# A change to a kernel

A Trainium2 kernel in raw Bass. Each change is traced through the code before it is run; then its result is given, and at the end why.

## The inputs

From the reference program:

~~~python
kernel_name = 'mk_xattn_ffn_d1_seqx_r2_58cb96'
~~~

The reference program's inputs, by name, type and shape:

~~~text
x: float32 [2, 2048, 512]
ctx_768: float32 [2, 77, 384]
L0_xattn_Wq: float32 [512, 512]
L0_xattn_bq: float32 [512]
L0_xattn_Wk: float32 [384, 512]
L0_xattn_bk: float32 [512]
L0_xattn_Wv: float32 [384, 512]
L0_xattn_bv: float32 [512]
L0_xattn_Wo: float32 [512, 512]
L0_xattn_bo: float32 [512]
L0_ffn_U1: float32 [512, 128]
L0_ffn_V1: float32 [128, 2048]
L0_ffn_b1: float32 [2048]
L0_ffn_U2: float32 [2048, 128]
L0_ffn_V2: float32 [128, 512]
L0_ffn_b2: float32 [512]
~~~

## The kernel

This version passes the check below. Parts that the changes do not touch are left out, as marked.

~~~python
import concourse.bass as bass
from concourse import mybir
from contextlib import ExitStack
F32 = mybir.dt.float32
F32R = mybir.dt.float32r
ALU = mybir.AluOpType
ACT = mybir.ActivationFunctionType
AX = mybir.AxisListType
P = 128
B, S, D = 2, 2048, 512
KV, CKV = 77, 384
H = 16
DH = D // H
GH = P // DH
G = H // GH
GW = GH * KV
HKV = H * KV
NCH = -(-HKV // P)
KD = D // P
KC = CKV // P
R, FF = 128, 2048
NFF = FF // P
EPS = 1e-5
CLAMP = 10000.0
SCALE = DH ** -0.5
PIECES = [(h, c) for h in range(H) for c in range(NCH) if c * P < (h + 1) * KV and (c + 1) * P > h * KV]
def head_at(q):
    return (q % G) * GH + q // G
NP = len(PIECES)
TA = 256
NA = B * S // TA
TPB = S // P
TB = 512
UB = TB // P
NB = B * S // TB
def num(j, b, d=0):
    return 2 * j + (b + d)
def there(total, j, b, d):
    return not isinstance(j, int) or 0 <= 2 * j + b + d < total
def shift(j, b, d):
    return j + (b + d) // 2, (b + d) % 2
def is_block(n, j, b):
    return isinstance(j, int) and 2 * j + b == n
def until(eng, sem, value):
    if not isinstance(value, int) or value > 0:
        eng.wait_ge(sem, value)
def pairs(total, body):
    for j in range(total // 2 + 1):
        body(j)
def xattn_ffn(nc, x, ctx_t, wq, wk, wv, wo, bias_cols, bv, bo, u1, v1, u2, v2, b2, out):
    x_t = x.rearrange("b (t p) d -> (b t) p d", p=P)
    y_dram = nc.dram_tensor("y_between", [B * S, D], F32).ap()
# ... lines 53 to 56 left out
    with stack:
        def sb(name, shape, dt=F32):
            return stack.enter_context(nc.sbuf_tensor(name, shape, dt))
        def sem(name):
            return stack.enter_context(nc.semaphore(name))
# ... lines 62 to 82 left out
        ss = sb("ss", [P, 4 * NCH * P])
        sc = ss[:, :].rearrange("p (s w) -> p s w", s=4)
        hg = ss[:, 0:4 * TB].rearrange("p (s t) -> p s t", s=4)
        fw = sb("fw", [P, 2 * FF + KD * R + D])
        z = sb("z", [P, 2, D])
        pt = sb("pt", [P, NCH, TA])
        vrows = sb("vrows", [P, B, NP, DH])
        wq_f = [ss[:, h * KD * D // 2:(h + 1) * KD * D // 2].rearrange("p (k n) -> p k n", k=KD) for h in range(2)]
        wv_f = ss[:, KD * D:KD * D + KC * D].rearrange("p (k n) -> p k n", k=KC)
# ... lines 92 to 120 left out
        bank = [stack.enter_context(nc.psum_tensor(f"bank{i}", [P, 512], F32)) for i in range(4, 8)]
        ps_s = stack.enter_context(nc.psum_tensor("ps_s", [P, 4, 512], F32))
# ... lines 123 to 129 left out
        y_out = [sem(f"y_out{i}") for i in range(4)]
        in_wk, in_wv, in_wo, in_ctx = (sem(n) for n in ("in_wk", "in_wv", "in_wo", "in_ctx"))
        in_wq = [sem(f"in_wq{i}") for i in range(2)]
        in_bias, in_bv, in_bo, in_b2 = (sem(n) for n in ("in_bias", "in_bv", "in_bo", "in_b2"))
        in_ffn, v_placed = sem("in_ffn"), sem("v_placed")
        const_ready, zeroed = sem("const_ready"), sem("zeroed")
        k_full, v_full, k_copied, v_copied = (sem(n) for n in ("k_full", "v_full", "k_copied", "v_copied"))
        wq_hi, wq_lo, wq_lo_pool, wo_hi, wo_lo, pad_zero = (
            sem(n) for n in ("wq_hi", "wq_lo", "wq_lo_pool", "wo_hi", "wo_lo", "pad_zero"))
        stats_done, mv_done, var_done, rstd_done, z_done = (
            sem(n) for n in ("stats_done", "mv_done", "var_done", "rstd_done", "z_done"))
# ... lines 141 to 159 left out
        PASSES = ((0, 0), (0, 1), (1, 0))
        def tile_row(j, b, u):
            return 2 * j + (b * TPB + u)
        def piece_rows(h, c):
            first, end = max(h * KV, c * P), min((h + 1) * KV, (c + 1) * P)
            return first - c * P, first - h * KV, end - first
        block = stack.enter_context(nc.Block())
        wq_half = lambda w, half: w[:, :, half * D // 2:(half + 1) * D // 2]
        TURNS, DOWNS = (4, 6, 8, 10), (5, 7, 9, 11)
        ADDS, STATS, NORMS = (1, 5, 9, 13), (5, 7, 9, 10), (12, 13, 14, 15)
        EARLY = 4
        def final(j, b, c):
            return is_block(NB - 1, j, b) and c == NFF - 1
        def early(j, b, c):
            return is_block(0, j, b) and c < EARLY
        @block.sync
        def _(sp):
            def held(value):
                return value if isinstance(value, int) else sp.snap(value)
            def load_x(j, b):
                jj, bb = j, b
                for u in range(2):
                    k = 2 * bb + u
                    row = held(tile_row(jj, bb, u))
                    until(sp, z_done, 2 * (2 * jj + bb - 2) + u + 1)
                    sp.dma_start(xa[:, k, :], x_t[row, :, :]).then_inc(in_x[k], 16)
# ... lines 186 to 190 left out
            load_x(0, 1)
            sp.dma_start(wv_f, wv).then_inc(in_wv, 16)
            sp.dma_start(wo_f, wo).then_inc(in_wo, 16)
            load_x(1, 0)
            load_x(1, 1)
            sp.wait_ge(v_copied, 2)
            sp.wait_ge(zeroed, 1)
            for q, (h, c) in enumerate(PIECES):
                p0, kv0, n = piece_rows(h, c)
                sp.dma_start(vrows[p0:p0 + n, :, q, :],
                             v_f[kv0:kv0 + n, :, head_at(h) * DH:(head_at(h) + 1) * DH]).then_inc(v_placed, 16)
                if q == NP // 2:
                    load_x(2, 0)
            def load_ffn():
                sp.wait_ge(k_full, 1)
                sp.dma_start(v1_f, v1).then_inc(in_ffn, 16)
                sp.dma_start(u2_f, u2).then_inc(in_ffn, 16)
                sp.dma_start(u1_f, u1).then_inc(in_ffn, 16)
                sp.dma_start(v2_f, v2).then_inc(in_ffn, 16)
            def load_y(j, b):
                until(sp, outs[b], 16 * UB * (j - 1))
                if is_block(2, j, b):
                    sp.wait_ge(ffn_lo[3], 1)
                sp.dma_start(y_of(j, b), y_b[j + b * (S // TB), :, :, :]).then_inc(in_y[b], 16)
            def body(j):
                for b in range(2):
                    if is_block(0, j, b):
                        sp.wait_ge(wo_lo, 1)
                    if is_block(3, j, b):
                        load_ffn()
                    if there(NA, j, b, 3) and not (is_block(0, j, b) or is_block(1, j, b)):
                        load_x(*shift(j, b, 3))
                    if is_block(NA - 2, j, b):
                        for k in range(2):
                            sp.wait_ge(y_out[k], 16 * (TB // TA))
                        sp.wait_ge(z_done, 2 * NA)
                        load_y(0, 0)
                    if is_block(NA, j, b):
                        for k in range(2, 4):
                            sp.wait_ge(y_out[k], 16 * (TB // TA))
                        sp.wait_ge(ffn_lo[1], 1)
                        load_y(0, 1)
                    if there(NA, j, b, -2):
                        for u in range(2):
                            k = 2 * b + u
                            row = held(tile_row(j - 1, b, u))
                            sp.wait_ge(y_done, 2 * num(j, b, -2) + u + 1)
                            sp.dma_start(y_t[row, :, :], xb[:, k, :]).then_inc(y_out[k], 16)
                    if there(NA, j, b, 0):
                        for u in range(2):
                            k = 2 * b + u
                            row = held(tile_row(j, b, u))
                            until(sp, y_out[k], 16 * j)
                            sp.dma_start(xb[:, k, :], x_t[row, :, :]).then_inc(in_xb[k], 16)
            pairs(NA, body)
            for k in range(4):
                sp.wait_ge(y_out[k], 16 * (NA // 2))
            def body2(j):
                for b in range(2):
                    if there(NB, j, b, 2):
                        load_y(j + 1, b)
                    if there(NB, j, b, -1):
                        jj, bb = shift(j, b, -1)
                        for t in range(UB):
                            row = UB * jj + (bb * TPB + t)
                            sp.wait_ge(o2_done, UB * num(j, b, -1) + t + 1)
                            sp.dma_start(out_t[row, :, :], y_of(jj, bb)[:, t, :])\
                              .then_inc(outs[bb], 16)
            for j in range(NB // 2 + 1):
                body2(j)
            for b in range(2):
                sp.wait_ge(outs[b], 16 * UB * (NB // 2))
        @block.gpsimd
        def _(pool):
            pool.memset(ident[:, :], 0.0).then_inc(const_ready, 1)
            pool.memset(mhalf[:, :], -0.5).then_inc(const_ready, 1)
            pool.memset(eps_c[:, :], EPS).then_inc(const_ready, 1)
            pool.wait_ge(const_ready, 3)
            pool.affine_select(out=ident[:, :], in_=ident[:, :], compare_op=ALU.not_equal, fill=1.0,
                               base=0, pattern=[[-1, P]], channel_multiplier=1).then_inc(const_ready, 1)
            def rstd_of(j, b):
                n = 2 * j + b
                pool.wait_ge(mv_done, 2 * n + 2)
                until(pool, z_done, 2 * n - 2)
                pool.tensor_tensor(var_e[:, 2 * b:2 * b + 2], mv[:, 2 * b:2 * b + 2, 1], eps_c[:, 0:2],
                                   ALU.add).then_inc(var_done, 1)
                pool.wait_ge(var_done, n + 1)
                pool.tensor_tensor(rstd[:, 2 * b:2 * b + 2], var_e[:, 2 * b:2 * b + 2], mhalf[:, 0:2],
                                   ALU.pow).then_inc(rstd_done, 1)
            rstd_of(0, 0)
            pool.memset(vrows[:, :, :, :], 0.0).then_inc(zeroed, 1)
            pool.wait_ge(wq_hi, 2)
            pool.tensor_tensor(wq_half(wq_r[:, 1, :, :], 1), wq_f[1],
                               wq_half(wq_r[:, 0, :, :], 1).bitcast(F32), ALU.subtract).then_inc(wq_lo_pool, 1)
            rstd_of(0, 1)
            pool.wait_ge(wo_hi, 1)
            pool.tensor_tensor(wo_r[:, 1, :, :], wo_f, wo_r[:, 0, :, :].bitcast(F32),
                               ALU.subtract).then_inc(wo_lo, 1)
            def heads(t, k):
                return t[:, k, 0:HKV].rearrange("p (h w) -> p h w", h=H)
            def subtract_max(j, b, u):
                k = 2 * b + u
                pool.wait_ge(s_max, 2 * num(j, b) + u + 1)
                pool.tensor_tensor(heads(sc, k), heads(sc, k),
                                   smax[:, k, :].unsqueeze(2).broadcast_to([P, H, KV]),
                                   ALU.subtract).then_inc(s_sub, 1)
            def normalise(j, b, u):
                k = 2 * b + u
                pool.wait_ge(s_rec, 2 * num(j, b) + u + 1)
                pool.tensor_tensor(heads(sc, k), heads(sc, k),
                                   rsum[:, k, :].unsqueeze(2).broadcast_to([P, H, KV]),
                                   ALU.mult).then_inc(s_norm, 1)
            def x_plus_bo(j, b, u):
                k = 2 * b + u
                if is_block(0, j, b) and u == 0:
                    pool.wait_ge(in_bo, 16)
                pool.wait_ge(in_xb[k], 16 * (j + 1))
                pool.tensor_tensor(xb[:, k, :], xb[:, k, :], bias_row[:, :], ALU.add).then_inc(xb_done, 1)
            def rstd2_of(j, b):
                n = 2 * j + b
                pool.wait_ge(mv2, UB * (n + 1))
                until(pool, z2_done, UB * n)
                pool.tensor_tensor(var_b[:, :, 0], mv_b[:, :, 1], eps_c[:, :], ALU.add).then_inc(var2, 1)
                pool.wait_ge(var2, n + 1)
                pool.tensor_tensor(rstd_b[:, :, 0], var_b[:, :, 0], mhalf[:, :], ALU.pow).then_inc(rstd2, 1)
            def body(j):
                for b in range(2):
                    if there(NA, j, b, -1):
                        normalise(*shift(j, b, -1), 1)
                    if is_block(1, j, b):
                        rstd_of(1, 1)
                    if there(NA, j, b, 0):
                        subtract_max(j, b, 0)
                    if is_block(NA - 1, j, b):
                        rstd2_of(0, 0)
                    if there(NA, j, b, -1):
                        x_plus_bo(*shift(j, b, -1), 0)
                        x_plus_bo(*shift(j, b, -1), 1)
                    if is_block(0, j, b):
                        rstd_of(1, 0)
                        normalise(0, 0, 0)
                    if there(NA, j, b, 0):
                        subtract_max(j, b, 1)
                        if not is_block(0, j, b):
                            normalise(j, b, 0)
                    if there(NA, j, b, 3) and not is_block(0, j, b):
                        rstd_of(*shift(j, b, 3))
            pairs(NA, body)
            def y_plus_b2(j, b, t):
                if is_block(0, j, b) and t == 0:
                    pool.wait_ge(in_b2, 16)
                pool.wait_ge(z2_done, UB * (2 * j + b) + t + 1)
                y = y_of(j, b)[:, t, :]
                pool.tensor_tensor(y, y, bias_row[:, :], ALU.add).then_inc(yb_done, 1)
            rstd2_of(0, 1)
            def body2(j):
                for b in range(2):
                    for c in range(NFF):
                        if c % 2 and there(NB, j, b, 0) and not final(j, b, c):
                            pool.wait_ge(h_hi_odd, 8 * num(j, b) + c // 2 + 1)
                            pool.tensor_tensor(hs[:, c % 4, 1, :], hg[:, c % 4, :],
                                               hs[:, c % 4, 0, :].bitcast(F32), ALU.subtract)\
                                .then_inc(h_lo_odd, 1)
                        if c == 11 and there(NB, j, b, 2):
                            rstd2_of(j + 1, b)
                        if c in ADDS and there(NB, j, b, 0):
                            y_plus_b2(j, b, ADDS.index(c))
            for j in range(NB // 2 + 1):
                body2(j)
        @block.scalar
        def _(act):
            act.dma_start(bias_c[:, :], bias_cols).then_inc(in_bias, 16)
            def turned_z(j, b):
                n = 2 * j + b
                for u in range(2):
                    bk_ = z_bank(j, b, u)
                    act.wait_ge(zt_full, 2 * n + u + 1)
                    act.activation(zt[:, 0, :, u * P:(u + 1) * P],
                                   bk_[:, :].rearrange("p (k t) -> p k t", k=KD), ACT.Copy).then_inc(zt_hi, 1)
            def q_copy(j, b, half):
                n = 2 * j + b
                act.wait_ge(q_full, 2 * n + half + 1)
                for i in range(2):
                    g = 2 * half + i
                    last = act.activation(qt[:, b, g, :], B4[:, i * TA:(i + 1) * TA], ACT.Identity,
                                          bias=bq_c[:, g:g + 1])
                last.then_inc(q_done, 1)
            for half in range(2):
                act.wait_ge(in_wq[half], 16)
# ... lines 380 to 389 left out
            def copy_probs(j, b, u, parts):
                s = 2 * (2 * j + b) + u
                for part in parts:
                    c0, bk_ = 4 * part, (B5, B6, B5)[part]
                    nch = min(4, NCH - c0)
                    act.wait_ge(pt_full, 3 * s + (part + 1))
                    act.activation(pt[:, c0:c0 + nch, u * P:(u + 1) * P],
                                   bk_[:, 0:nch * P].rearrange("p (c t) -> p c t", c=nch),
                                   ACT.Copy).then_inc(pt_copied, 1)
            def exponent(j, b, u):
                k = 2 * b + u
                act.wait_ge(s_sub, 2 * num(j, b) + u + 1)
                act.activation(sc[:, k, 0:HKV], sc[:, k, 0:HKV], ACT.Exp).then_inc(s_exp, 1)
            def heads_high(j, b):
                n = 2 * j + b
                for half, bk_ in ((0, B5), (1, B6)):
                    act.wait_ge(pv_full, 2 * n + half + 1)
                    act.activation(ot[:, 0, 2 * half:2 * half + 2, :],
                                   bk_[:, :].rearrange("p (g t) -> p g t", g=2), ACT.Copy).then_inc(ot_hi, 1)
            def ffn_high(i):
                hi, src = ((u1_r[:, 0, :, :], u1_f), (v1_r[:, 0, :], v1_f), (v2_r[:, 0, :], v2_f),
                           (u2_r[:, 0, :, :], u2_f))[i]
                act.activation(hi, src, ACT.Copy).then_inc(ffn_hi[i], 1)
            def turned_z2(j, b, t):
                act.wait_ge(z2t_full, UB * (2 * j + b) + t + 1)
                act.activation(z2t[:, 0, :, t * P:(t + 1) * P],
                               z2_bank(j, b, t).rearrange("p (k t) -> p k t", k=KD),
                               ACT.Copy).then_inc(z2t_hi, 1)
            def p1_high(j, b):
                act.wait_ge(p1_full, 2 * j + b + 1)
                act.activation(p1t[:, b, 0, :], p1_bank(j, b)[:, :], ACT.Copy).then_inc(p1_hi, 1)
# ... lines 421 to 464 left out
            def gelu(j, b, c):
                n = NFF * num(j, b) + c
                act.wait_ge(h_full, n + 1)
                if not isinstance(j, int) or n >= 4:
                    if c % 2:
                        act.wait_ge(h_lo_odd, 8 * num(j, b) + (c + 1) // 2 - 2)
                    else:
                        act.wait_ge(h_lo, 8 * num(j, b) + c // 2 - 1)
                act.activation(hg[:, c % 4, :], ps_s[:, c % 4, :], ACT.Gelu_apprx_tanh,
                               bias=b1_c[:, c:c + 1]).then_inc(h_gelu, 1)
            pairs(NA, body)
            def q2_high(j, b):
                act.wait_ge(u2_done, NFF * (2 * j + b + 1))
                act.activation(q2t[:, 0, :], (B4, B5)[b][:, :], ACT.Copy).then_inc(q2_hi, 1)
            def body2(j):
                for b in range(2):
                    for c in range(NFF):
                        if there(NB, j, b, 0):
                            n = NFF * num(j, b) + c
                            if not early(j, b, c):
                                gelu(j, b, c)
                            if c % 2:
                                if not isinstance(j, int) or n >= 4:
                                    act.wait_ge(u2_done, n - 3)
                                act.wait_ge(h_gelu, n + 1)
                                act.activation(hs[:, c % 4, 0, :], hg[:, c % 4, :], ACT.Copy)\
                                   .then_inc(h_hi_odd, 1)
                        if c == 3 and there(NB, j, b, -1):
                            q2_high(*shift(j, b, -1))
                        if c in TURNS and there(NB, j, b, 1):
                            turned_z2(*shift(j, b, 1), TURNS.index(c))
                        if c == 13 and there(NB, j, b, 1):
                            p1_high(*shift(j, b, 1))
            for j in range(NB // 2 + 1):
                body2(j)
        @block.vector
        def _(dve):
            def norm_stats(j, b, u):
                k = 2 * b + u
                n = 2 * (2 * j + b) + u
                dve.wait_ge(in_x[k], 16 * (j + 1))
                until(dve, z_done, n - 3)
                dve.bn_stats(stats[:, k, :], xa[:, k, :]).then_inc(stats_done, 1)
                dve.wait_ge(stats_done, n + 1)
                dve.memset(stall[:, :], 0.0)
                dve.bn_aggr(mv[:, k, :], stats[:, k, :]).then_inc(mv_done, 1)
            def norm_z(j, b):
                n = 2 * j + b
                dve.wait_ge(rstd_done, n + 1)
                for u in range(2):
                    k = 2 * b + u
                    until(dve, zt_full, 2 * n + u - 1)
                    dve.tensor_scalar(z[:, u, :], xa[:, k, :], mv[:, k, 0:1], rstd[:, k:k + 1],
                                      ALU.subtract, ALU.mult).then_inc(z_done, 1)
            def turned_z(j, b):
                n = 2 * j + b
                for u in range(2):
                    bk_ = z_bank(j, b, u)
                    dve.wait_ge(zt_hi, 2 * n + u + 1)
                    dve.tensor_tensor(zt[:, 1, :, u * P:(u + 1) * P],
                                      bk_[:, :].rearrange("p (k t) -> p k t", k=KD),
                                      zt[:, 0, :, u * P:(u + 1) * P].bitcast(F32),
                                      ALU.subtract).then_inc(zt_lo, 1)
            def v_sum(b):
                dve.wait_ge(v_full, b + 1)
                dve.tensor_tensor(v_f[:, b, :], (B5, B7)[b][0:KV, :], bias_row[0:KV, :],
                                  ALU.add).then_inc(v_copied, 1)
            norm_stats(0, 0, 0)
            norm_stats(0, 0, 1)
            norm_z(0, 0)
            dve.wait_ge(wq_hi, 1)
            dve.tensor_tensor(wq_half(wq_r[:, 1, :, :], 0), wq_f[0],
                              wq_half(wq_r[:, 0, :, :], 0).bitcast(F32), ALU.subtract).then_inc(wq_lo, 1)
            turned_z(0, 0)
            dve.wait_ge(k_full, 1)
            dve.wait_ge(in_bias, 16)
            for g in range(G):
                src = ps_s[:, g // 3, (g % 3) * B * KV:(g % 3 + 1) * B * KV]
                last = dve.tensor_scalar(kt[:, g, :, :].rearrange("p b w -> p (b w)"), src,
                                         bk_c[:, g:g + 1], SCALE, ALU.add, ALU.mult)
            last.then_inc(k_copied, 1)
            norm_stats(0, 1, 0)
            norm_stats(0, 1, 1)
            norm_z(0, 1)
            dve.wait_ge(in_bv, 16)
            v_sum(0)
            v_sum(1)
            for k in range(4):
                last = dve.memset(sc[:, k, HKV:], 0.0)
            last.then_inc(pad_zero, 1)
            turned_z(0, 1)
            def clip(j, b, u):
                k, s = 2 * b + u, 2 * (2 * j + b) + u
                dve.wait_ge(s_full, s + 1)
                until(dve, pt_full, 3 * (s - 3))
                dve.tensor_scalar(sc[:, k, 0:HKV].rearrange("p (g w) -> p g w", g=G), ps_s[:, :, 0:GW],
                                  CLAMP, -CLAMP, ALU.min, ALU.max).then_inc(s_clip, 1)
            def heads(k):
                return sc[:, k, 0:HKV].rearrange("p (h w) -> p h w", h=H)
            def maxima(j, b, u):
                k, s = 2 * b + u, 2 * (2 * j + b) + u
                dve.wait_ge(s_clip, s + 1)
                dve.tensor_reduce(smax[:, k, :], heads(k), AX.X, ALU.max).then_inc(s_max, 1)
            def sums(j, b, u):
                k, s = 2 * b + u, 2 * (2 * j + b) + u
                dve.wait_ge(s_exp, s + 1)
                dve.tensor_reduce(ssum[:, k, :], heads(k), AX.X, ALU.add).then_inc(s_sum, 1)
                dve.wait_ge(s_sum, s + 1)
                dve.reciprocal(rsum[:, k, :], ssum[:, k, :]).then_inc(s_rec, 1)
            def heads_low(j, b):
                n = 2 * j + b
                for half, bk_ in ((0, B5), (1, B6)):
                    dve.wait_ge(ot_hi, 2 * n + half + 1)
                    dve.tensor_tensor(ot[:, 1, 2 * half:2 * half + 2, :],
                                      bk_[:, :].rearrange("p (g t) -> p g t", g=2),
                                      ot[:, 0, 2 * half:2 * half + 2, :].bitcast(F32),
                                      ALU.subtract).then_inc(ot_lo, 1)
            def y_sum(j, b, u):
                k, s = 2 * b + u, 2 * (2 * j + b) + u
                dve.wait_ge(o_full, s + 1)
                dve.wait_ge(xb_done, s + 1)
                dve.tensor_tensor(xb[:, k, :], B7[:, :], xb[:, k, :], ALU.add).then_inc(y_done, 1)
            def ffn_low(i):
                dve.wait_ge(ffn_hi[i], 1)
                lo, src, hi = ((u1_r[:, 1, :, :], u1_f, u1_r[:, 0, :, :]), (v1_r[:, 1, :], v1_f, v1_r[:, 0, :]),
                               (v2_r[:, 1, :], v2_f, v2_r[:, 0, :]), (u2_r[:, 1, :, :], u2_f, u2_r[:, 0, :, :]))[i]
                dve.tensor_tensor(lo, src, hi.bitcast(F32), ALU.subtract).then_inc(ffn_lo[i], 1)
            def norm_stats2(j, b, t):
                n = UB * (2 * j + b) + t
                dve.wait_ge(in_y[b], 16 * (j + 1))
                dve.bn_stats(stats_b[:, t, :], y_of(j, b)[:, t, :]).then_inc(stats2, 1)
                dve.wait_ge(stats2, n + 1)
                dve.memset(stall[:, :], 0.0)
                dve.bn_aggr(mv_b[:, t, :], stats_b[:, t, :]).then_inc(mv2, 1)
            def norm_z2(j, b, t):
                n = 2 * j + b
                dve.wait_ge(rstd2, n + 1)
                until(dve, z2t_full, UB * (n - 1) + t + 1)
                dve.tensor_scalar(z2[:, t, :], y_of(j, b)[:, t, :], mv_b[:, t, 0:1], rstd_b[:, t, :],
                                  ALU.subtract, ALU.mult).then_inc(z2_done, 1)
            def turned_z2(j, b, t):
                dve.wait_ge(z2t_hi, UB * (2 * j + b) + t + 1)
                dve.tensor_tensor(z2t[:, 1, :, t * P:(t + 1) * P],
                                  z2_bank(j, b, t).rearrange("p (k t) -> p k t", k=KD),
                                  z2t[:, 0, :, t * P:(t + 1) * P].bitcast(F32),
                                  ALU.subtract).then_inc(z2t_lo, 1)
            def p1_low(j, b):
                dve.wait_ge(p1_hi, 2 * j + b + 1)
                dve.tensor_tensor(p1t[:, b, 1, :], p1_bank(j, b)[:, :], p1t[:, b, 0, :].bitcast(F32),
                                  ALU.subtract).then_inc(p1_lo, 1)
            def h_split(j, b, c):
                n = NFF * num(j, b) + c
                dve.wait_ge(h_gelu, n + 1)
                if not isinstance(j, int) or n >= 4:
                    dve.wait_ge(u2_done, n - 3)
                dve.tensor_copy(hs[:, c % 4, 0, :], hg[:, c % 4, :]).then_inc(h_hi, 1)
                dve.wait_ge(h_hi, 8 * num(j, b) + c // 2 + 1)
                dve.tensor_tensor(hs[:, c % 4, 1, :], hg[:, c % 4, :],
                                  hs[:, c % 4, 0, :].bitcast(F32), ALU.subtract).then_inc(h_lo, 1)
            def first_blocks():
                clip(0, 0, 0)
                maxima(0, 0, 0)
                norm_stats(1, 0, 0)
                norm_stats(1, 0, 1)
                clip(0, 0, 1)
                norm_z(1, 0)
                sums(0, 0, 0)
                maxima(0, 0, 1)
                turned_z(1, 0)
                clip(0, 1, 0)
                norm_stats(1, 1, 0)
                sums(0, 0, 1)
                maxima(0, 1, 0)
                norm_stats(1, 1, 1)
                clip(0, 1, 1)
                norm_z(1, 1)
                maxima(0, 1, 1)
                sums(0, 1, 0)
                turned_z(1, 1)
                norm_stats(2, 0, 0)
                norm_stats(2, 0, 1)
                sums(0, 1, 1)
                heads_low(0, 0)
            def body(j):
                if isinstance(j, int) and j == 0:
                    first_blocks()
                    return
                for b in range(2):
                    here, before = there(NA, j, b, 0), there(NA, j, b, -1)
                    for u in range(2):
                        if here:
                            clip(j, b, u)
                            maxima(j, b, u)
                        if u == 0 and is_block(NA - 1, j, b):
                            norm_stats2(0, 0, 2)
                            norm_stats2(0, 0, 3)
                            ffn_low(0)
                        if u == 1 and is_block(NA - 1, j, b):
                            for t in range(UB):
                                norm_z2(0, 0, t)
                        if u == 1 and here:
                            sums(j, b, 0)
                        if u == 0 and there(NA, j, b, 2):
                            norm_z(j + 1, b)
                        if is_block(NA, j, b) and u == 0:
                            ffn_low(1)
                            p1_low(0, 0)
                            ffn_low(2)
                        if there(NA, j, b, -2):
                            y_sum(j - 1, b, u)
                        if is_block(NA, j, b) and u == 0:
                            ffn_low(3)
                        if is_block(NA + 1, j, b) and u == 0:
                            h_split(0, 0, 2)
                        if is_block(NA - 2, j, b):
                            norm_stats2(0, 0, u)
                        if there(NA, j, b, 3):
                            norm_stats(*shift(j, b, 3), u)
                    if there(NA, j, b, 2):
                        turned_z(j + 1, b)
                    if is_block(NA - 1, j, b):
                        turned_z2(0, 0, 0)
                        turned_z2(0, 0, 1)
                    if here and not is_block(NA - 1, j, b):
                        sums(j, b, 1)
                    if is_block(NA, j, b):
                        norm_stats2(0, 1, 0)
                        norm_stats2(0, 1, 1)
                    if before:
                        heads_low(*shift(j, b, -1))
                    if is_block(NA - 1, j, b):
                        turned_z2(0, 0, 2)
                        turned_z2(0, 0, 3)
                        sums(j, b, 1)
                    if is_block(NA, j, b):
                        norm_stats2(0, 1, 2)
                        norm_stats2(0, 1, 3)
                        h_split(0, 0, 0)
            pairs(NA, body)
            def q2_low(j, b):
                dve.wait_ge(q2_hi, 2 * j + b + 1)
                dve.tensor_tensor(q2t[:, 1, :], (B4, B5)[b][:, :], q2t[:, 0, :].bitcast(F32),
                                  ALU.subtract).then_inc(q2_lo, 1)
            def out_sum(j, b, t):
                n = UB * (2 * j + b) + t
                dve.wait_ge(o2_full, n + 1)
                dve.wait_ge(yb_done, n + 1)
                y = y_of(j, b)[:, t, :]
                dve.tensor_tensor(y, o2_bank(j, b, t), y, ALU.add).then_inc(o2_done, 1)
# ... lines 714 to 741 left out
        def _(pe):
            def product(ps, lhs, rhs, first=True, last=True):
                for i, (a, c) in enumerate(PASSES):
                    mm = pe.matmul(ps, lhs(a), rhs(c), start=first and i == 0,
                                   stop=last and i == len(PASSES) - 1)
                return mm
            def turn_z(j, b):
                n = 2 * j + b
                for u in range(2):
                    bk_ = z_bank(j, b, u)
                    pe.wait_ge(z_done, 2 * n + u + 1)
                    if u == 0:
                        if isinstance(j, int) and n < 3:
                            until(pe, zt_lo, 2 * n - 1)
                        else:
                            pe.wait_ge(pt_copied, 6 * n - 13)
                    elif is_block(2, j, b):
                        pe.wait_ge(v_copied, 2)
                    elif is_block(3, j, b):
                        pe.wait_ge(zt_lo, 2 * n)
                    else:
                        until(pe, q_done, 2 * n)
                    for k in range(KD):
                        last = pe.transpose(bk_[:, k * P:(k + 1) * P], z[:, u, k * P:(k + 1) * P],
                                            ident[:, :])
                    last.then_inc(zt_full, 1)
            def project_q(j, b, half):
                n = 2 * j + b
                pe.wait_ge(zt_lo, 2 * n + 2)
                if half:
                    pe.wait_ge(q_done, 2 * n + 1)
                elif is_block(2, j, b) or is_block(3, j, b):
                    pe.wait_ge(q_done, 2 * n)
                for i in range(2):
                    g = 2 * half + i
                    for k in range(KD):
                        last = product(B4[:, i * TA:(i + 1) * TA],
                                       lambda a: wq_r[:, a, k, g * P:(g + 1) * P],
                                       lambda a: zt[:, a, k, :], k == 0, k == KD - 1)
                last.then_inc(q_full, 1)
            def scores(j, b, u):
                n = 2 * j + b
                pe.wait_ge(q_done, 2 * n + 2)
                until(pe, s_clip, 2 * n + u)
                for g in range(G):
                    for i in range(GH):
                        rows = slice(i * DH, (i + 1) * DH)
                        last = pe.matmul(ps_s[:, i, g * KV:(g + 1) * KV], qt[rows, b, g, u * P:(u + 1) * P],
                                         kt[rows, g, b, :])
                last.then_inc(s_full, 1)
            def turn_probs(j, b, u, parts):
                k, n = 2 * b + u, 2 * j + b
                s = 2 * n + u
                for part in parts:
# ... lines 796 to 808 left out
                            pe.wait_ge(ot_lo, 2 * n)
                    elif part == 2:
                        pe.wait_ge(pt_copied, 3 * s + 1)
                    for c in range(4 * part, min(4 * part + 4, NCH)):
                        last = pe.transpose(bk_[:, (c % 4) * P:(c % 4 + 1) * P],
                                            sc[:, k, c * P:(c + 1) * P], ident[:, :])
                    last.then_inc(pt_full, 1)
            def value_steps(g):
                mine = [[(q, c) for q, (hh, c) in enumerate(PIECES) if hh == i * G + g] for i in range(GH)]
                for k in range(max(len(m) for m in mine)):
                    for head, m in enumerate(mine):
                        if k < len(m):
                            yield head, *m[k], k == 0, k == len(m) - 1
            def weigh_values(j, b):
                n = 2 * j + b
                pe.wait_ge(pt_copied, 6 * n + 6)
                for half, bk_ in ((0, B5), (1, B6)):
                    if half and (not isinstance(j, int) or n + 3 < NA):
                        pe.wait_ge(zt_lo, 2 * (n + 3) + 1)
                    for i in range(2):
                        for head, q, c, first, final in value_steps(2 * half + i):
                            d0 = head * DH
                            last = pe.matmul(bk_[d0:d0 + DH, i * TA:(i + 1) * TA], vrows[:, b, q, :],
                                             pt[:, c, :], start=first, stop=final)
                    last.then_inc(pv_full, 1)
            def project_out(j, b, u):
                n = 2 * j + b
                pe.wait_ge(ot_lo, 2 * n + 2)
                until(pe, y_done, 2 * n + u)
                for k in range(KD):
                    last = product(B7[:, :], lambda a: ot[:, a, k, u * P:(u + 1) * P],
                                   lambda a: wo_r[:, a, k, :], k == 0, k == KD - 1)
                last.then_inc(o_full, 1)
            def turn_z2(j, b, t):
                n = 2 * j + b
                pe.wait_ge(z2_done, UB * n + t + 1)
                if is_block(0, j, b):
                    until(pe, z2t_lo, t - 1)
                elif t == 0:
                    until(pe, p1_lo, n)
                else:
                    pe.wait_ge(z2t_lo, UB * n + t)
                for k in range(KD):
                    last = pe.transpose(z2_bank(j, b, t)[:, k * P:(k + 1) * P], z2[:, t, k * P:(k + 1) * P],
                                        ident[:, :])
                last.then_inc(z2t_full, 1)
            def project_u1(j, b):
                n = 2 * j + b
                pe.wait_ge(z2t_lo, UB * (n + 1))
                for k in range(KD):
                    last = product(p1_bank(j, b)[:, :], lambda a: u1_r[:, a, k, :], lambda a: z2t[:, a, k, :],
                                   k == 0, k == KD - 1)
                last.then_inc(p1_full, 1)
            def v_product(b):
                for k in range(KC):
                    last = pe.matmul((B5, B7)[b][0:KV, :], ctxt_f[:, k, b, :], wv_f[:, k, :],
                                     start=k == 0, stop=k == KC - 1)
                last.then_inc(v_full, 1)
            def keep_warm(n):
                for i in range(n):
                    pe.transpose(B6[:, 0:P], ident[:, :], ident[:, :])
            pe.wait_ge(const_ready, 4)
            keep_warm(36)
            def project_k(g):
                for k in range(KC):
                    last = pe.matmul(ps_s[:, g // 3, (g % 3) * B * KV:(g % 3 + 1) * B * KV],
                                     wk_f[:, k, g * P:(g + 1) * P],
                                     ctxt_f[:, k, :, :].rearrange("p b w -> p (b w)"),
                                     start=k == 0, stop=k == KC - 1)
                return last
            pe.wait_ge(in_ctx, 16)
            pe.wait_ge(in_wk, 16)
            project_k(0)
            project_k(1)
            turn_z(0, 0)
            project_k(2)
            project_k(3).then_inc(k_full, 1)
            pe.wait_ge(wq_lo, 1)
            project_q(0, 0, 0)
            pe.wait_ge(wq_lo_pool, 1)
            project_q(0, 0, 1)
            pe.wait_ge(in_wv, 16)
            v_product(0)
            turn_z(0, 1)
            v_product(1)
            pe.wait_ge(k_copied, 1)
            def hidden(j, b, c):
                n = 2 * j + b
                if c == 0:
                    pe.wait_ge(p1_lo, n + 1)
                if not isinstance(j, int) or NFF * n + c >= 4:
                    pe.wait_ge(h_gelu, NFF * n + c - 3)
                product(ps_s[:, c % 4, :], lambda a: v1_r[:, a, c * P:(c + 1) * P],
                        lambda a: p1t[:, b, a, :]).then_inc(h_full, 1)
            def project_u2(j, b, c):
                n = 2 * j + b
                if final(j, b, c):
                    pe.wait_ge(h_lo_last, 1)
                elif c % 2:
                    pe.wait_ge(h_lo_odd, 8 * n + (c + 1) // 2)
                else:
                    pe.wait_ge(h_lo, 8 * n + c // 2 + 1)
                if c == 0:
                    until(pe, q2_lo, n - 1)
                product((B4, B5)[b][:, :], lambda a: u2_r[:, a, c, :], lambda a: hs[:, c % 4, a, :],
                        c == 0, c == NFF - 1).then_inc(u2_done, 1)
            def body(j):
                for b in range(2):
                    here, before, after = there(NA, j, b, 0), there(NA, j, b, -1), there(NA, j, b, 1)
                    for u in range(2):
                        if here:
                            scores(j, b, u)
                        if before:
                            if isinstance(j, int) and num(j, b, -1) == 0 and u == 0:
                                pe.wait_ge(pad_zero, 1)
                            turn_probs(*shift(j, b, -1), u, (0, 1))
                        if is_block(NA, j, b) and u == 0:
                            pe.wait_ge(ffn_lo[0], 1)
                            project_u1(0, 0)
                        if is_block(NA, j, b) and u == 1:
                            hidden(0, 0, 1)
                        if after:
                            project_q(*shift(j, b, 1), u)
                        if before:
                            turn_probs(*shift(j, b, -1), u, (2,))
                        if there(NA, j, b, -2):
                            if isinstance(j, int) and num(j, b, -2) == 0 and u == 0:
                                pe.wait_ge(wo_lo, 1)
                                pe.wait_ge(zt_lo, 8)
                            project_out(j - 1, b, u)
                        if is_block(NA, j, b) and u == 0:
                            pe.wait_ge(ffn_lo[1], 1)
                            hidden(0, 0, 0)
                        if is_block(NA + 1, j, b) and u == 0:
                            pe.wait_ge(ffn_lo[3], 1)
                            project_u2(0, 0, 0)
                    if there(NA, j, b, 2):
                        turn_z(j + 1, b)
                    if is_block(NA - 1, j, b):
                        pe.wait_ge(s_clip, 2 * NA)
                        turn_z2(0, 0, 0)
                        turn_z2(0, 0, 1)
                    if before:
                        if is_block(1, j, b):
                            pe.wait_ge(v_placed, 16 * NP)
                        weigh_values(*shift(j, b, -1))
                    if is_block(NA - 1, j, b):
                        turn_z2(0, 0, 2)
                        turn_z2(0, 0, 3)
                    if is_block(NA, j, b):
                        hidden(0, 0, 2)
                        hidden(0, 0, 3)
            pairs(NA, body)
            def project_v2(j, b, t):
                n = 2 * j + b
                pe.wait_ge(q2_lo, n + 1)
                if is_block(0, j, b) and t == 0:
                    pe.wait_ge(ffn_lo[2], 1)
                    pe.wait_ge(y_done, 2 * NA)
                if not is_block(NB - 1, j, b) or t == 0:
                    until(pe, o2_done, UB * n + t)
                product(o2_bank(j, b, t), lambda a: q2t[:, a, t * P:(t + 1) * P],
                        lambda a: v2_r[:, a, :]).then_inc(o2_full, 1)
            def body2(j):
                for b in range(2):
                    for c in range(NFF):
                        if there(NB, j, b, 0) and not early(j, b, c):
                            hidden(j, b, c)
                        if c >= 3 and there(NB, j, b, 0) and not (is_block(0, j, b) and c == 3):
                            project_u2(j, b, c - 3)
                        if c < 3 and there(NB, j, b, -1):
                            project_u2(*shift(j, b, -1), NFF + c - 3)
                        if c in TURNS and there(NB, j, b, 1):
                            turn_z2(*shift(j, b, 1), TURNS.index(c))
                        if c in DOWNS and there(NB, j, b, -1):
                            project_v2(*shift(j, b, -1), DOWNS.index(c))
                        if c == 12 and there(NB, j, b, 1):
                            project_u1(*shift(j, b, 1))
            for j in range(NB // 2 + 1):
                body2(j)
def layouts(inputs):
    import numpy as np
    at = lambda name: np.asarray(inputs[name])
    rows = lambda w: w.reshape(-1, P, w.shape[1]).transpose(1, 0, 2)
    yield "x", at("x")
    yield "ctx_t", at("ctx_768").transpose(2, 0, 1).reshape(KC, P, B, KV).transpose(1, 0, 2, 3)
    yield "wq", rows(at("L0_xattn_Wq")).reshape(P, KD, 2, D // 2).transpose(2, 0, 1, 3)
    for n in ("Wk", "Wv", "Wo"):
        yield n, rows(at("L0_xattn_" + n))
    yield "bias_cols", np.concatenate([at(n) for n in ("L0_xattn_bq", "L0_xattn_bk", "L0_ffn_b1")]).reshape(-1, P).T
    yield "bv", at("L0_xattn_bv")
    yield "bo", at("L0_xattn_bo")
# ... lines 1001 to 1005 left out
def kernel(**inputs):
# ... lines 1007 to 1011 left out
    for name, a in layouts(inputs):
        a = np.ascontiguousarray(a)
        arrays[f"in_{name}"] = a
        args.append(nc.dram_tensor(f"in_{name}", a.shape, mybir.dt.from_np(a.dtype), kind="ExternalInput").ap())
    out = nc.dram_tensor("out", inputs["x"].shape, F32, kind="ExternalOutput").ap()
# ... lines 1017 to 1020 left out
~~~

## The check

Each version is built for the chip and then run in the instruction-level simulator with its race detector on. The run must end, and the outputs must be finite and agree with the reference within bounds. A version can fail by a data race, a semaphore race, a deadlock, NaN or inf, wrong values, a read of memory that it has not written, or a refusal by the build. The simulator fills memory that was never written with NaN and refuses most reads of bytes that still belong to an earlier tile.

## Change 1, to the kernel above

~~~diff
--- before.py
+++ after.py
@@ -268,6 +268,7 @@
             pool.wait_ge(const_ready, 3)
             pool.affine_select(out=ident[:, :], in_=ident[:, :], compare_op=ALU.not_equal, fill=1.0,
                                base=0, pattern=[[-1, P]], channel_multiplier=1).then_inc(const_ready, 1)
+            pool.memset(vrows[:, :, :, :], 0.0).then_inc(zeroed, 1)
             def rstd_of(j, b):
                 n = 2 * j + b
                 pool.wait_ge(mv_done, 2 * n + 2)
@@ -278,7 +279,6 @@
                 pool.tensor_tensor(rstd[:, 2 * b:2 * b + 2], var_e[:, 2 * b:2 * b + 2], mhalf[:, 0:2],
                                    ALU.pow).then_inc(rstd_done, 1)
             rstd_of(0, 0)
-            pool.memset(vrows[:, :, :, :], 0.0).then_inc(zeroed, 1)
             pool.wait_ge(wq_hi, 2)
             pool.tensor_tensor(wq_half(wq_r[:, 1, :, :], 1), wq_f[1],
                                wq_half(wq_r[:, 0, :, :], 1).bitcast(F32), ALU.subtract).then_inc(wq_lo_pool, 1)
@@ -548,10 +548,6 @@
             norm_z(0, 1)
             dve.wait_ge(in_bv, 16)
             v_sum(0)
-            v_sum(1)
-            for k in range(4):
-                last = dve.memset(sc[:, k, HKV:], 0.0)
-            last.then_inc(pad_zero, 1)
             turned_z(0, 1)
             def clip(j, b, u):
                 k, s = 2 * b + u, 2 * (2 * j + b) + u
@@ -624,6 +620,10 @@
             def first_blocks():
                 clip(0, 0, 0)
                 maxima(0, 0, 0)
+                v_sum(1)
+                for k in range(4):
+                    last = dve.memset(sc[:, k, HKV:], 0.0)
+                last.then_inc(pad_zero, 1)
                 norm_stats(1, 0, 0)
                 norm_stats(1, 0, 1)
                 clip(0, 0, 1)
@@ -885,12 +885,11 @@
             project_k(3).then_inc(k_full, 1)
             pe.wait_ge(wq_lo, 1)
             project_q(0, 0, 0)
+            pe.wait_ge(in_wv, 16)
+            v_product(0)
             pe.wait_ge(wq_lo_pool, 1)
             project_q(0, 0, 1)
-            pe.wait_ge(in_wv, 16)
-            v_product(0)
             turn_z(0, 1)
-            v_product(1)
             pe.wait_ge(k_copied, 1)
             def hidden(j, b, c):
                 n = 2 * j + b
@@ -918,6 +917,8 @@
                     for u in range(2):
                         if here:
                             scores(j, b, u)
+                        if is_block(0, j, b) and u == 0:
+                            v_product(1)
                         if before:
                             if isinstance(j, int) and num(j, b, -1) == 0 and u == 0:
                                 pe.wait_ge(pad_zero, 1)
~~~

### Trace

1. Hunks in order.
   - Pool: `memset(vrows)` with `zeroed` moves ahead of `rstd_of(0, 0)`.
   - DVE: `v_sum(1)` (B7, `bias_row`, `v_f[:, 1]`, `v_copied`) and the pad memsets of `sc` (`pad_zero`) leave the prologue and go into `first_blocks` after `maxima(0, 0, 0)`.
   - PE: `v_product(0)` (B5, `wv_f`, `ctxt_f`) moves between the two halves of `project_q(0, 0)`.
   - PE: `v_product(1)` (B7) moves into `body(0)` after `scores(0, 0, 0)`.

2. Does the earlier memset touch bytes still in use? `vrows` is its own `sb`. The old memset followed only `mv_done` 2, which orders no PE or ACT read, so it was never held behind a staging read. Its users are the piece DMAs, behind `sp.wait_ge(zeroed, 1)`. `rstd_of(0, 0)` merely starts later, and `zeroed` still reaches 1 once.

3. `v_product(0)` now writes B5 before `project_q(0, 0, 1)`. Could B5 still hold z(0,0)? PE has already passed `pe.wait_ge(zt_lo, 2 * n + 2)` = 2 in `project_q(0, 0, 0)`, so both DVE reads are finished. `project_q` uses B4, a different bank. `in_wv` needs only an SP load gated by none of these steps.

4. Next, `wv_f` inside `ss`. KD*D = 2048 and KC*D = 1536, so it covers columns 2048..3584. Each `sc` slot is 1280 wide: slot 0 is 0..1280, slot 1 is 1280..2560, slot 2 is 2560..3840, slot 3 is 3840..5120. `v_product(1)` now reads `wv_f` after `scores(0, 0, 0)`, while `clip(0, 0, 0)` may write 0..1232. These are disjoint. Pool's subtraction and ACT's exponent of that slot stay in 0..1232 too.

5. `clip(0, 0, 1)` writes 1280..2512, which does overlap `wv_f`. On DVE it follows `v_sum(1)`, whose `dve.wait_ge(v_full, b + 1)` = 2 is attached to the last matmul of `v_product(1)`. The slot 1 pad, 2512..2560, also follows it.

6. Columns 0..2048 hold `wq_f`. Does `clip(0, 0, 0)` hit an unfinished Pool read of half 1? `s_full` 1 comes after PE passed `wq_lo_pool` 1 and `wq_lo` 1. The slot 0 pad at 1232..1280 is later still.

7. Waits on the late `v_copied` 2. PE order: `turn_z(0, 1)`, `k_copied`, `scores(0, 0, 0)` (q_done 2), `v_product(1)`, `project_q(0, 1, 0)`, `scores(0, 0, 1)`, `project_q(0, 1, 1)`, `turn_z(1, 0)`. The last, at u = 1, waits `v_copied` 2. DVE order: `turned_z(0, 1)`, `clip(0, 0, 0)` (s_full 1), `maxima`, `v_sum(1)` (v_full 2). PE issues both signals before it waits, so no cycle forms between them.

8. SP waits `v_copied` 2 before the piece DMAs. The loads needed earlier are already issued: `load_x(1, 1)` needs `z_done` 3 and 4, from `norm_z(0, 1)`. `load_x(2, 0)` needs `z_done` 5 and 6 from `norm_z(1, 0)`. That needs `rstd_done` 3, so Pool must pass `subtract_max(0, 0, 0)`, which needs only `s_max` 1. `v_placed` 16*25 is awaited first in block 1.

9. B7 afterwards: `turn_z(0, 1)` precedes `v_product(1)` in both orders, and `turn_z(1, 0)` has its `v_copied` 2 wait. `project_out` on B7 comes at block 2. B5 and B6 in `turn_probs` come at block 1, after PE passed `v_copied` 2. `z_bank` itself is left out.

10. Pads: PE's first transpose of padded columns follows `pe.wait_ge(pad_zero, 1)`; the fourth memset carries the increment, on one DVE queue as before. Through `sc`, ACT and Pool write only `0:HKV`, so the pads are disjoint from those writes.

11. `ctxt_f` is declared in left-out lines, as is the `bo` load into `bias_row`. The `x` loads into `xb` follow SP's `v_copied` wait. An ACT wait on `v_copied` 2 placed before `q_copy(0, 0, 1)` or `turned_z(0, 1)` would make a cycle. Those ACT lines are not printed, and `in_bo` is needed only in block 1, by `x_plus_bo`.

12. The riskiest access is the late read of `wv_f` against `clip(0, 0, 1)`, closed by `v_sum(1)` waiting `v_full` 2 ahead of it. The printed lines close every suspicion; the residue is an unseen ACT wait. The forecast is a pass.

Verdict before the run: it passes the check (chance of passing: 80 in 100).

### Result

The version passed the check. It also gave the right result on a Trainium2 chip.

## Why change 1 passed

A near version failed with a data race:

~~~text
RaceCondition: Single-core race (core 0)
READ(ss) without proper synchronization with prior op WRITE(ss) which is DVE instruction #26, but this READ is only synchronized with DVE instructions through #23.
Prior Instruction I-2092 : DVE Memset out=[dt.float32@ss_set+2512:[[5120, 128], [1, 48]]] mode=Const constant=0 
Current Instruction I-3761 :  PE Matmult out=[dt.float32@bank7_set:[[512, 77], [1, 512]]] in=[dt.float32@ss_set+2048:[[5120, 128], [1, 512]], dt.float32@once_set+77:[[2048, 128], [1, 77]]] start_tensor_calc=True stop_tensor_calc=False tile_size=(128, 128) tile_position=(0, 0) 
~~~

From that version to this one:

~~~diff
--- before.py
+++ after.py
@@ -549,7 +549,4 @@
             dve.wait_ge(in_bv, 16)
             v_sum(0)
-            for k in range(4):
-                last = dve.memset(sc[:, k, HKV:], 0.0)
-            last.then_inc(pad_zero, 1)
             turned_z(0, 1)
             def clip(j, b, u):
@@ -625,4 +622,7 @@
                 maxima(0, 0, 0)
                 v_sum(1)
+                for k in range(4):
+                    last = dve.memset(sc[:, k, HKV:], 0.0)
+                last.then_inc(pad_zero, 1)
                 norm_stats(1, 0, 0)
                 norm_stats(1, 0, 1)
~~~

The easiest break was inside `ss`. `wv_f` fills columns 2048 to 3584, and `sc` slot 1 fills 1280 to 2560 with its pad at 2512 to 2560. `v_product(1)` reads `wv_f`, and the change moves that read behind `scores(0, 0, 0)`. Every DVE write into the shared columns must therefore wait for it.

The line that does this is `dve.wait_ge(v_full, b + 1)` in `v_sum(1)`, with value 2, raised by the last matmul of `v_product(1)`. The pad memsets and `clip(0, 0, 1)` come after it on DVE. `clip(0, 0, 0)` comes before it but writes only columns 0 to 1232.

The near version kept the memsets in the prologue, behind `v_sum(0)` only. Its message names the pair: the DVE Memset at `ss_set+2512`, 48 wide (the slot 1 pad), and the PE Matmult into bank7 reading 512 columns from `ss_set+2048`. That read was synchronized only through DVE #23, while the memset is #26. Moving the memsets behind `v_sum(1)` is the whole difference. The ordering rule comes from the code's waits; the race itself comes from the message. In the original kernel `v_sum(1)` also stood ahead of the memsets.

The trace in hindsight. The forecast was right. Step 5 decided it: `v_full` 2 holds both `clip(0, 0, 1)` and the slot 1 pad. Step 2 has one false clause: "followed only `mv_done` 2". `rstd_of(0, 0)` also waits for `var_done` 1; the conclusion stands. Its list of the users of `vrows` is also short: `weigh_values` reads it on PE, behind `v_placed`. Step 9's "precedes `v_product(1)` in both orders" is true but does not show that DVE and ACT had finished reading that bank, and `z_bank` is left out. Step 11 rested on unseen ACT lines and on the unseen `bo` load into `bias_row`. Step 12's "The printed lines close every suspicion" is therefore too strong, since these and `z_bank` are not printed. The passing run settles that the build and simulator met no cycle and no reported race there. The chip run gave the right result. The other counts hold: 25 pieces, `z_done` 3 to 6, and slots of 1280 columns.

To carry over. When a matmul that reads a staged weight is moved later, list every write that reuses the columns it reads, small pad memsets included, and check that each is ordered behind that matmul's completion, as the wait for `v_full` 2 does here.
